# Pool-engine ordering around the per-head query copies and clears (`queries_now`, `clear_queries`) in the attention and MoE kernel

A Trainium2 kernel in raw Bass, reviewed for correctness before it was run.

## The reference

~~~python
import numpy as np
import jax
import jax.numpy as jnp
def _softmax(x, axis=-1):
    return jax.nn.softmax(x, axis=axis)
def _gelu(x):
    return jax.nn.gelu(x, approximate=True)
def _silu(x):
    return jax.nn.silu(x)
def _sigmoid(x):
    return jax.nn.sigmoid(x)
def _layernorm(x, axis=-1, eps=1e-05):
    m = jnp.mean(x, axis=axis, keepdims=True)
    v = jnp.var(x, axis=axis, keepdims=True)
    return (x - m) / jnp.sqrt(v + eps)
def _scatter_add(tgt, idx, src, axis=0):
    return tgt.at[idx].add(src)
def _segment_sum(src, seg, n):
    return jax.ops.segment_sum(src, seg, n)
kernel_name = 'mk_xattn_ffn_d1_seqx_r4_293de5'
def setup_inputs(seed: int=0):
    np.random.seed(seed)
    _w = jnp.asarray
    def _rec_inputs():
        import jax
        import jax.numpy as jnp
        _rk = jax.random.key(seed)
        x = 7.22e-05 + 1 * jax.random.normal(jax.random.fold_in(_rk, 1), (2, 512, 512), jnp.float32)
        _lenS = 512 - jax.random.randint(jax.random.fold_in(_rk, 7), (2,), 0, max(1, 512 // 4) + 1, jnp.int32)
        _lenS2 = 1024 - jax.random.randint(jax.random.fold_in(_rk, 8), (2,), 0, max(1, 1024 // 4) + 1, jnp.int32)
        _ctx_2048P = jax.random.normal(jax.random.fold_in(_rk, 11), (2, 16, 512), jnp.float32)
        _ctx_2048c = jax.random.dirichlet(jax.random.fold_in(_rk, 511), 0.3 * jnp.ones((16,), jnp.float32), (2, 1024))
        _ctx_2048t = jnp.einsum('bsk,bkd->bsd', _ctx_2048c, _ctx_2048P)
        _ctx_2048t = _ctx_2048t * jax.lax.rsqrt(jnp.mean(jnp.square(_ctx_2048t)) + 1e-12) * 0.953939
        ctx_2048 = -0.000514642 + 1.00011 * (_ctx_2048t + 0.3 * jax.random.normal(jax.random.fold_in(_rk, 611), (2, 1024, 512), jnp.float32))
        return (x, ctx_2048)
    x, ctx_2048 = _rec_inputs()
    def _L0_xattn_setup():
        import jax, jax.numpy as jnp
        import numpy as np
        D_MODEL = 512
        NUM_HEADS = 16
        HEAD_DIM = D_MODEL // NUM_HEADS
        def _fq_sym(x, axis):
            s = jnp.max(jnp.abs(x), axis=axis, keepdims=True) / 127.0
            s = jnp.maximum(s, 1e-08)
            q = jnp.clip(jnp.round(x / s), -127.0, 127.0) * s
            return x + jax.lax.stop_gradient(q - x)
        def _fq_unsigned(x, axis):
            s = jnp.max(x, axis=axis, keepdims=True) / 255.0
            s = jnp.maximum(s, 1e-08)
            q = jnp.clip(jnp.round(x / s), 0.0, 255.0) * s
            return x + jax.lax.stop_gradient(q - x)
        key = jax.random.key(seed)
        ks = jax.random.split(key, 8)
        B, N, M, C = (2, 512, 128, D_MODEL)
        return {'x': jax.random.normal(ks[0], (B, N, C), jnp.float32), 'cond': jax.random.normal(ks[1], (B, M, C), jnp.float32), 'Wq': jax.random.normal(ks[2], (C, C), jnp.float32) * 0.02, 'bq': jnp.zeros((C,), jnp.float32), 'Wkv': jax.random.normal(ks[3], (C, 2 * C), jnp.float32) * 0.02, 'bkv': jnp.zeros((2 * C,), jnp.float32), 'Wp': jax.random.normal(ks[4], (C, C), jnp.float32) * 0.02, 'bp': jnp.zeros((C,), jnp.float32)}
    _L0_xattn_all = _L0_xattn_setup()
    _L0_xattn_in = {k: v for k, v in _L0_xattn_all.items() if k in ('Wq', 'bq', 'Wkv', 'bkv', 'Wp', 'bp')}
    del _L0_xattn_all
    def _L0_ffn_setup():
        import jax, jax.numpy as jnp
        import numpy as np
        GOLDEN_CENTER = 1.0 / np.e
        GOLDEN_LOWER = 0.5 - np.log(4.0 / 3.0)
        GOLDEN_UPPER = 0.5
        def _golden_weights(x, Wr, temperature):
            inh = jax.nn.sigmoid(x @ Wr / temperature)
            in_zone = (inh >= GOLDEN_LOWER) & (inh <= GOLDEN_UPPER)
            distance = jnp.abs(inh - GOLDEN_CENTER)
            weights = jnp.exp(-distance / 0.1) * in_zone.astype(x.dtype)
            wsum = jnp.sum(weights, axis=-1, keepdims=True)
            no_expert = wsum < 1e-08
            fb = jnp.exp(-distance / 0.3)
            _, top2 = jax.lax.top_k(fb, 2)
            fb_mask = jnp.sum(jax.nn.one_hot(top2, weights.shape[-1], dtype=x.dtype), axis=-2)
            fb_w = fb * fb_mask
            fb_w = fb_w / jnp.maximum(jnp.sum(fb_w, axis=-1, keepdims=True), 1e-08)
            weights = jnp.where(no_expert, fb_w, weights)
            weights = weights / jnp.maximum(jnp.sum(weights, axis=-1, keepdims=True), 1e-08)
            return weights
        key = jax.random.key(seed)
        ks = jax.random.split(key, 5)
        B, T, D, E, F = (2, 512, 512, 8, 512)
        s_in = 1.0 / np.sqrt(D)
        s_f = 1.0 / np.sqrt(F)
        return {'x': jax.random.normal(ks[0], (B, T, D), dtype=jnp.float32), 'Wg': jax.random.normal(ks[1], (E, D, F), dtype=jnp.float32) * s_in, 'Wu': jax.random.normal(ks[2], (E, D, F), dtype=jnp.float32) * s_in, 'Wd': jax.random.normal(ks[3], (E, F, D), dtype=jnp.float32) * s_f, 'Wr': jax.random.normal(ks[4], (D, E), dtype=jnp.float32) * s_in, 'temperature': jnp.ones((1,), dtype=jnp.float32)}
    _L0_ffn_all = _L0_ffn_setup()
    _L0_ffn_in = {k: v for k, v in _L0_ffn_all.items() if k in ('Wg', 'Wu', 'Wd', 'Wr', 'temperature')}
    del _L0_ffn_all
    return {'x': x, 'ctx_2048': ctx_2048, 'L0_xattn_Wq': _L0_xattn_in['Wq'], 'L0_xattn_bq': _L0_xattn_in['bq'], 'L0_xattn_Wkv': _L0_xattn_in['Wkv'], 'L0_xattn_bkv': _L0_xattn_in['bkv'], 'L0_xattn_Wp': _L0_xattn_in['Wp'], 'L0_xattn_bp': _L0_xattn_in['bp'], 'L0_ffn_Wg': _L0_ffn_in['Wg'], 'L0_ffn_Wu': _L0_ffn_in['Wu'], 'L0_ffn_Wd': _L0_ffn_in['Wd'], 'L0_ffn_Wr': _L0_ffn_in['Wr'], 'L0_ffn_temperature': _L0_ffn_in['temperature']}
def reference(x, ctx_2048, L0_xattn_Wq, L0_xattn_bq, L0_xattn_Wkv, L0_xattn_bkv, L0_xattn_Wp, L0_xattn_bp, L0_ffn_Wg, L0_ffn_Wu, L0_ffn_Wd, L0_ffn_Wr, L0_ffn_temperature):
    import jax
    import jax.numpy as jnp
    def _L0_xattn_ref(x, cond, Wq, bq, Wkv, bkv, Wp, bp):
        import jax, jax.numpy as jnp
        import numpy as np
        D_MODEL = 512
        NUM_HEADS = 16
        HEAD_DIM = D_MODEL // NUM_HEADS
        def _fq_sym(x, axis):
            s = jnp.max(jnp.abs(x), axis=axis, keepdims=True) / 127.0
            s = jnp.maximum(s, 1e-08)
            q = jnp.clip(jnp.round(x / s), -127.0, 127.0) * s
            return x + jax.lax.stop_gradient(q - x)
        def _fq_unsigned(x, axis):
            s = jnp.max(x, axis=axis, keepdims=True) / 255.0
            s = jnp.maximum(s, 1e-08)
            q = jnp.clip(jnp.round(x / s), 0.0, 255.0) * s
            return x + jax.lax.stop_gradient(q - x)
        B, N, C = x.shape
        H, hd = (NUM_HEADS, HEAD_DIM)
        q = (x @ Wq + bq).reshape(1, B * N, H, hd)
        kv = (cond @ Wkv + bkv).reshape(1, -1, 2, H, hd)
        k, v = (kv[:, :, 0], kv[:, :, 1])
        scale = 1.0 / np.sqrt(hd).astype(np.float32)
        q = jnp.transpose(q * scale, (0, 2, 1, 3))
        k = jnp.transpose(k, (0, 2, 1, 3))
        v = jnp.transpose(v, (0, 2, 1, 3))
        q = _fq_sym(q, axis=-1)
        k = _fq_sym(k, axis=-1)
        v = _fq_sym(v, axis=2)
        attn = jnp.einsum('bhqd,bhkd->bhqk', q, k)
        attn = jax.nn.softmax(attn.astype(jnp.float32), axis=-1)
        attn = _fq_unsigned(attn, axis=-1)
        out = jnp.einsum('bhqk,bhkd->bhqd', attn, v)
        out = jnp.transpose(out, (0, 2, 1, 3)).reshape(B, N, C)
        return out @ Wp + bp
    def _L0_ffn_ref(x, Wg, Wu, Wd, Wr, temperature):
        import jax, jax.numpy as jnp
        import numpy as np
        GOLDEN_CENTER = 1.0 / np.e
        GOLDEN_LOWER = 0.5 - np.log(4.0 / 3.0)
        GOLDEN_UPPER = 0.5
        def _golden_weights(x, Wr, temperature):
            inh = jax.nn.sigmoid(x @ Wr / temperature)
            in_zone = (inh >= GOLDEN_LOWER) & (inh <= GOLDEN_UPPER)
            distance = jnp.abs(inh - GOLDEN_CENTER)
            weights = jnp.exp(-distance / 0.1) * in_zone.astype(x.dtype)
            wsum = jnp.sum(weights, axis=-1, keepdims=True)
            no_expert = wsum < 1e-08
            fb = jnp.exp(-distance / 0.3)
            _, top2 = jax.lax.top_k(fb, 2)
            fb_mask = jnp.sum(jax.nn.one_hot(top2, weights.shape[-1], dtype=x.dtype), axis=-2)
            fb_w = fb * fb_mask
            fb_w = fb_w / jnp.maximum(jnp.sum(fb_w, axis=-1, keepdims=True), 1e-08)
            weights = jnp.where(no_expert, fb_w, weights)
            weights = weights / jnp.maximum(jnp.sum(weights, axis=-1, keepdims=True), 1e-08)
            return weights
        weights = _golden_weights(x, Wr, temperature)
        gate = jnp.einsum('btd,edf->betf', x, Wg)
        up = jnp.einsum('btd,edf->betf', x, Wu)
        h = jax.nn.silu(gate) * up
        e_out = jnp.einsum('betf,efd->betd', h, Wd)
        out = jnp.einsum('bte,betd->btd', weights, e_out)
        return out
    x = x + _L0_xattn_ref(_layernorm(x, axis=-1), ctx_2048, L0_xattn_Wq, L0_xattn_bq, L0_xattn_Wkv, L0_xattn_bkv, L0_xattn_Wp, L0_xattn_bp)
    x = x + _L0_ffn_ref(_layernorm(x, axis=-1), L0_ffn_Wg, L0_ffn_Wu, L0_ffn_Wd, L0_ffn_Wr, L0_ffn_temperature)
    return x
_drawn_inputs = setup_inputs
def setup_inputs(seed=0):
    import zlib
    import numpy as np
    out = dict(_drawn_inputs(seed))
    spreads = {'L0_xattn_bq': (0.0, 0.46), 'L0_xattn_bkv': (0.0, 0.1), 'L0_xattn_bp': (0.0, 0.1)}
    factors = {}
    for name, (base, spread) in spreads.items():
        noise = np.random.default_rng([zlib.crc32(name.encode()), seed]).standard_normal(out[name].shape)
        drawn = base * np.exp(spread * noise) if base else spread * noise
        out[name] = jnp.asarray(drawn.astype(out[name].dtype))
    for name, factor in factors.items():
        out[name] = (out[name] * factor).astype(out[name].dtype)
    return out
~~~

## The kernel before

This version failed with a data race:

~~~text
RaceCondition: Serialization hazard (Pool instruction with Q7 core 0 reading SBUF partitions 64-79 then Pool instruction with Q7 core 4 reading SBUF partitions 64-79): the earlier instruction is Pool instruction #79 and engine Pool is only synchronized with Pool instructions through #75 when the current instruction issues; two Q7 cores both reading, or both writing, the same 16 SBUF partitions at the same time can corrupt data and hang the Pool engine (seen on trn2 hardware). Make the Pool engine wait for the earlier instruction's completion before it issues the current one.
Earlier instruction:
I-1005 :  PL TensorCopy out=[dt.float16@work_set+1789056:[[27648, 64], [256, 4], [1, 128]]] in=[dt.float16@query_region_set+524288:[[8192, 64], [1024, 4], [1, 128]]]  update:S[q_now_ready]++1
Current instruction:
I-1007 :  PL TensorScalarPtr wait:S[wp_hi]>=4 out=[dt.float32@spare_set+10240:[[12288, 128], [1, 512]]] in=[dt.float32@spare_set+10240:[[12288, 128], [1, 512]], dt.float32@v_fold_set:[[4, 128], [1, 1]]] op0=AluOpType.mult reverse0=False op1=AluOpType.bypass reverse1=False apply_transpose=False is_tensor_scalar_addr=False is_scalar_tensor_tensor=False is_tensor_tensor_scan=False negate_second_output=False  update:S[pool_step]++1
~~~

Parts that the change does not touch are left out, as marked.

~~~python
import concourse.bass as bass
from concourse import mybir
from contextlib import ExitStack
import numpy as np
F32, F16, BF16 = mybir.dt.float32, mybir.dt.float16, mybir.dt.bfloat16
I16, I32 = mybir.dt.int16, mybir.dt.int32
ALU = mybir.AluOpType
ACT = mybir.ActivationFunctionType
AX = mybir.AxisListType
P = 128
T, S, D = 1024, 2048, 512
H, HD = 16, 32
HQ = 8
E, F = 8, 512
HALF = T // 2
DK = D // P
QT, KT = T // P, S // P
SG = S // 512
WS = 64.0
PS = 2.0 ** 14
SUBNORMAL = 2.0 ** 24
Q_BANKS = (4, 5, 7, 3)
LN255 = float(np.log(255.0))
HALVES = (slice(0, 2), slice(2, 4))
PASSES = ((0, 0), (0, 1), (1, 0))
LN_EPS = 1e-5
RSQRT_GUESS = 0x5F3759DF
GOLDEN_CENTER = float(1.0 / np.e)
GOLDEN_LOWER = float(0.5 - np.log(4.0 / 3.0))
GOLDEN_UPPER = 0.5
class Steps:
    def __init__(self, engine, sem, base=0, passed=None):
        self.engine, self.sem, self.base, self.n, self.passed = engine, sem, base, 0, passed
    def mark(self, instruction):
        self.n += 1
# ... lines 36 to 39 left out
    def link(self, instruction):
        self.mark(instruction)
        self.engine.wait_ge(self.sem, self.base + self.n)
        if self.passed:
            self.passed()
def before(k, n):
    return max(k - n, 0) if isinstance(k, int) else k - n
def xattn_moe(nc, A_x, A_ctx, A_wq, A_bq, A_wkv, A_bkv, A_wp, A_bp, A_wg, A_wu, A_wd, A_wr, A_temp, out):
# ... lines 48 to 51 left out
    x1_rows = nc.dram_tensor("x1_rows", (T, 2 * D), F16, kind="Internal").ap()
    w_rows = [w.rearrange("e (c p) n -> e p c n", p=P) for w in (A_wg, A_wu, A_wd)]
    ctx = ExitStack()
    with ctx:
        def sb(name, shape, dt=F32):
            return ctx.enter_context(nc.sbuf_tensor(name, shape, dt))
        def sem(name):
            return ctx.enter_context(nc.semaphore(name))
# ... lines 60 to 167 left out
        psum = ctx.enter_context(nc.psum_tensor("psum", [P, 8, 512], F32))
# ... lines 169 to 196 left out
        att_hi, x1_normed, x1_hi, x1_cut = sem("att_hi"), sem("x1_normed"), sem("x1_hi"), sem("x1_cut")
        q_cleared = sem("q_cleared")
        q_now_ready, x1_stats, pool_passed = (sem(n) for n in ("q_now_ready", "x1_stats", "pool_passed"))
        deviation_ready = sem("deviation_ready")
        logits_full = sem("logits_full")
# ... lines 202 to 213 left out
        y_ready = [sem(f"y_ready{b}") for b in range(2)]
        y_added = [sem(f"y_added{t}") for t in range(DK)]
        rows_stored = sem("rows_stored")
        stored, sp_passed = sem("stored"), sem("sp_passed")
        block = ctx.enter_context(nc.Block())
        @block.sync
        def _(sp):
            def passed():
                sp.sem_inc(sp_passed, 1)
            def load_ctx(g):
                sp.dma_start(ctx_raw, ctx_g[bass.ds(g, 1)].rearrange("a p s d -> (a p) s d")).then_inc(ctx_in, 16)
            load_ctx(0)
            with nc.allow_non_contiguous_dma("small constants"):
                for row in (0, 32):
                    sp.dma_start(bias_raw[row:row + 1, 0, :], A_bkv[0:D].unsqueeze(0)).then_inc(bias_in, 16)
                    sp.dma_start(bias_raw[row:row + 1, 1, :], A_bq.unsqueeze(0)).then_inc(bias_in, 16)
                sp.dma_start(wkv_raw[:, :, 0:D], wkv_v[:, :, 0:D]).then_inc(wkv_in[0], 16)
                sp.dma_start(bv_col[:, :], A_bkv[D:2 * D].rearrange("(m p) -> p m", p=P)).then_inc(small_in, 16)
                sp.dma_start(wkv_raw[:, :, D:2 * D], wkv_v[:, :, D:2 * D]).then_inc(wkv_in[1], 16)
            def transpose_ctx(g):
                for t in range(DK):
                    if t in (0, DK // 2):
                        sp.wait_ge(ctx_cut, 2 * g + t // 2 + 1)
                        passed()
                    sp.dma_start_transpose(ctx_T[:, bass.ds(g, 1), t].rearrange("p a k t -> p (a k) t"),
                                           ctx_hl[:, t].rearrange("p l d -> p (l d)")).then_inc(ctxT_in[t], 16)
            def transpose_keys(i, b):
                sp.wait_ge(k_cut_ready[b], i + 1)
                passed()
                sp.dma_start_transpose(key_parts[:, :, bass.ds(i * 2 * P + b * P, P)], k_cut[b].rearrange("p h r d -> p (h r d)")
                                       ).then_inc(kT_in[b], 16)
            def transpose_x(j):
                sp.wait_ge(x_cut, j + 1)
                passed()
                sp.dma_start_transpose(tok_T[:, :, bass.ds(j * P, P)], x_hl.rearrange("p l d -> p (l d)")).then_inc(xT_in, 16)
            def key_pair(i):
                transpose_keys(i, 0)
                transpose_keys(i, 1)
                transpose_x(i)
            transpose_ctx(0)
            with nc.allow_non_contiguous_dma("small constants"):
                sp.dma_start(bp_all, A_bp.partition_broadcast(P)).then_inc(small_in, 16)
                sp.dma_start(temp[:, :], A_temp.partition_broadcast(P)).then_inc(small_in, 16)
                sp.dma_start(wr_raw[:, :, :], A_wr.rearrange("(c p) e -> p c e", p=P)).then_inc(small_in, 16)
            for n in range(2):
                half = slice(n * QT // 2, (n + 1) * QT // 2)
                sp.dma_start(resid[:, half, :], x_t[:, half, :]).then_inc(x_in[n], 16)
                if n == 0:
                    load_ctx(1)
            sp.dma_start(wp_raw, A_wp.rearrange("(c p) n -> p c n", p=P)).then_inc(wp_in, 16)
            with sp.Fori(0, SG - 2) as g:
                transpose_ctx(g + 1)
                key_pair(2 * g)
                load_ctx(g + 2)
                key_pair(2 * g + 1)
            transpose_ctx(SG - 1)
            for n in range(DK):
                key_pair(2 * SG - DK + n)
                if n == 0:
                    sp.dma_start(wq_raw, A_wq.rearrange("(c p) n -> p c n", p=P)).then_inc(wq_in, 16)
            for b in range(2):
                sp.wait_ge(kT_in[b], 16 * KT // 2)
            sp.wait_ge(xT_in, 16 * QT)
            sp.wait_ge(x_biased, QT)
            with sp.Fori(0, QT // 2) as i:
                for b in range(2):
                    sp.wait_ge(q_cut_ready[b], i + 1)
                    passed()
                    sp.dma_start_transpose(q_int[:, :, bass.ds(i * 2 * P + b * P, P)], q_cut[b].rearrange("p h r d -> p (h r d)")
                                           ).then_inc(qT_in[b], 16)
                sp.wait_ge(v_halved, i + 1)
                passed()
                sp.dma_start_transpose(v_int[:, :, bass.ds(i * P, P)], v_T_int[:, bass.ds(i, 1), :].rearrange("p a k -> p (a k)")
                                       ).then_inc(vT_in, 16)
            sp.wait_ge(vT_in, 16 * DK)
            def load_weights(k, e, matrices=range(3)):
                for m in matrices:
                    sp.wait_ge(w_ready[m], k)
                    passed()
                    src = w_rows[m][bass.ds(e, 1)].rearrange("a p c n -> (a p) c n")
                    sp.dma_start(w_raw[m], src).then_inc(w_in[m], 16)
            def transpose_attention(j):
                sp.wait_ge(att_cut, j + 1)
                passed()
                sp.dma_start_transpose(att_T, att_hl.rearrange("p l d -> p (l d)")).then_inc(attT_in, 16)
            def store_rows(j):
                sp.wait_ge(x1_cut, j + 1)
                passed()
                rows = x1_hl.rearrange("p l d -> p (l d)")
                sp.dma_start_transpose(tok_T[:, :, bass.ds(j * P, P)], rows).then_inc(x1T_in, 16)
                sp.dma_start(x1_rows[bass.ds(j * P, P), :], rows).then_inc(rows_stored, 16)
                sp.dma_start(out_rows[bass.ds(j * P, P), :], x1).then_inc(stored, 16)
            def transpose_tile(i, first, after_rows):
                for h in range(H):
                    u = H * i + h
                    sp.wait_ge(exp_done, u + 1)
                    passed()
                    if not first or h >= 4:
                        sp.wait_ge(pv_done, u - 3)
                        passed()
                    sp.dma_start_transpose(p_T[h % 4], p_bits[h % 4]).then_inc(probsT_in[h % 4], 16)
                    if first and h in (9, 11, 13):
                        sp.wait_ge(v_rounded, DK)
                        load_weights(0, 0, [(h - 9) // 2])
                    if h == 2 and after_rows:
                        store_rows(i - 2)
                    if h == 3 and not first:
                        transpose_attention(i - 1)
            transpose_tile(0, True, False)
            transpose_tile(1, False, False)
            with sp.Fori(2, QT) as i:
                transpose_tile(i, False, True)
            store_rows(QT - 2)
            transpose_attention(QT - 1)
            store_rows(QT - 1)
            def transpose_selected(i, par):
                for t in range(DK):
                    sp.wait_ge(gathered[par][t], 16 * i + 16)
                    if t == 0:
                        sp.wait_ge(up_full, DK * before(2 * i + par, 1))
                    passed()
                    sp.dma_start_transpose(x_sel_T[par][:, t], x_sel[par][:, t, :]).then_inc(selT_in[par], 16)
            def experts(k0):
                i0 = k0 // 2
                if k0:
                    load_weights(k0, 0)
                load_weights(k0 + 1, 1)
                transpose_selected(i0, 0)
                with sp.Fori(0, E // 2 - 1) as i:
                    transpose_selected(i + i0, 1)
                    load_weights(2 * i + 2 + k0, 2 * i + 2)
                    transpose_selected(i + 1 + i0, 0)
                    load_weights(2 * i + 3 + k0, 2 * i + 3)
                transpose_selected(E // 2 - 1 + i0, 1)
            experts(0)
            sp.wait_ge(n_ready, 1)
            with sp.If(sp.value_load(n_max[0:1, 0:1], min_val=0, max_val=T) > HALF):
                experts(E)
            sp.wait_ge(rows_stored, 16 * QT)
            sp.wait_ge(stored, 16 * QT)
        @block.gpsimd
        def _(pool):
            def passed():
                pool.sem_inc(pool_passed, 1)
            own = Steps(pool, pool_step)
            nc.gpsimd.memset(ln255[:, :], LN255).then_inc(const_ready, 1)
            own.mark(nc.gpsimd.memset(bias_one[:, :], 0.0))
            own.link(nc.gpsimd.memset(bias_hl[:, :, :], 0.0))
            for row in (0, 32):
                own.link(nc.gpsimd.memset(bias_one[row:row + 1, :], 1.0))
            pool.sem_inc(const_ready, 2)
            for n in range(HALF // P):
                own.link(nc.gpsimd.iota(scratch[:, :].bitcast(I32), pattern=[[1, P]], base=n * P, channel_multiplier=0))
                own.link(nc.gpsimd.tensor_copy(slot_row[:, n * P:n * P + P], scratch[:, :].bitcast(I32)))
            nc.gpsimd.iota(token[:, 0, :], pattern=[[P, QT]], base=0, channel_multiplier=1).then_inc(tri_ready, 1)
            nc.gpsimd.iota(token[:, 1, :], pattern=[[P, QT]], base=0, channel_multiplier=0).then_inc(tri_ready, 1)
            nc.gpsimd.iota(token[:, 2, :], pattern=[[0, QT]], base=0, channel_multiplier=1).then_inc(tri_ready, 1)
            own.link(nc.gpsimd.memset(scratch[:, :], 1.0))
            own.link(nc.gpsimd.tensor_copy(ones[:, :], scratch[:, :]))
            own.link(nc.gpsimd.affine_select(out=scratch[:, :], in_=scratch[:, :], compare_op=ALU.is_gt, fill=0.0,
                                             base=0, pattern=[[1, P]], channel_multiplier=-1))
            nc.gpsimd.tensor_copy(earlier[:, :], scratch[:, :]).then_inc(tri_ready, 1)
            own.link(nc.gpsimd.memset(lower_tri[:, :, :], 1.0))
            nc.gpsimd.affine_select(out=lower_tri[:, :, :], in_=lower_tri[:, :, :], compare_op=ALU.is_gt, fill=0.0,
                                    base=0, pattern=[[1, E], [-1, E]], channel_multiplier=0).then_inc(tri_ready, 1)
            def rsqrt_steps(own, var, y, t):
                own.link(nc.gpsimd.tensor_scalar(var, var, LN_EPS, None, ALU.add))
                own.link(nc.gpsimd.tensor_scalar(y.bitcast(I32), var.bitcast(I32), -0.5, float(RSQRT_GUESS), ALU.mult, ALU.add))
                for _ in range(3):
                    own.link(nc.gpsimd.tensor_tensor(t, y, y, ALU.mult))
                    own.link(nc.gpsimd.tensor_tensor(t, t, var, ALU.mult))
                    own.link(nc.gpsimd.tensor_scalar(t, t, -0.5, 1.5, ALU.mult, ALU.add))
                    own.link(nc.gpsimd.tensor_tensor(y, y, t, ALU.mult))
            def row(j):
                return resid[:, bass.ds(j, 1), :].rearrange("p a d -> p (a d)")
            def keys_low(j):
                for b in range(2):
                    pool.wait_ge(k_hi, 2 * j + b + 1)
                    nc.gpsimd.tensor_tensor(k_cut[b][:, :, 1, :], k_deq[b], k_cut[b][:, :, 0, :], ALU.subtract
                                            ).then_inc(k_cut_ready[b], 1)
            def x_low(j):
                pool.wait_ge(x_hi, j + 1)
                nc.gpsimd.tensor_tensor(x_hl[:, 1, :], x_norm, x_hl[:, 0, :], ALU.subtract).then_inc(x_cut, 1)
                nc.gpsimd.tensor_tensor(row(j), row(j), bp_all, ALU.add).then_inc(x_biased, 1)
            keys_low(0)
            pool.wait_ge(ln_summed, 1)
            own.mark(nc.gpsimd.tensor_copy(ln_mean[:, :], ln_mv[:, :, 0]))
            own.link(nc.gpsimd.tensor_copy(ln_a[:, :], ln_mv[:, :, 1]))
            rsqrt_steps(own, ln_a[:, :], ln_rstd[:, :], ln_b[:, :])
            pool.sem_inc(ln_ready, 1)
            pool.wait_ge(small_in, 64)
            x_low(0)
            with pool.Fori(1, QT) as j:
                keys_low(j)
                x_low(j)
            def queries_now(i, second):
                pairs = slice(DK * second, DK * second + DK)
                for parity in range(2):
                    rows = slice(64 * parity, 64 * parity + 64)
                    nc.gpsimd.tensor_copy(q_now[second][rows, parity:HQ:2, :], q_int[rows, pairs, bass.ds(i * P, P)]).then_inc(q_now_ready, 1)
            def clear_queries(own, second):
                for parity in range(2):
                    rows = slice(64 - 64 * parity, 128 - 64 * parity)
                    nc.gpsimd.memset(q_now[second][rows, parity:HQ:2, :], 0.0).then_inc(q_cleared, 1)
            norm_steps = 15
            def attention_lo(j):
                pool.wait_ge(att_hi, j + 1)
                nc.gpsimd.tensor_tensor(att_hl[:, 1, :], att, att_hl[:, 0, :], ALU.subtract).then_inc(att_cut, 1)
            def add_rows(j):
                for half in range(2):
                    columns = slice(256 * half, 256 * half + 256)
                    pool.wait_ge(proj_out, 2 * j + half + 1)
                    passed()
                    nc.gpsimd.tensor_tensor(x1[:, columns], x1[:, columns], row(j)[:, columns], ALU.add).then_inc(x1_added, 1)
            def deviation(j):
                add_rows(j)
                pool.wait_ge(x1_stats, j + 1)
                passed()
                own = Steps(pool, pool_step, norm_base + norm_steps * j, passed)
                own.link(nc.gpsimd.tensor_copy(ln1_var[:, :], ln1_mv[:, 1:2]))
                rsqrt_steps(own, ln1_var[:, :], ln1_y[:, :], ln1_t[:, :])
                assert own.n == norm_steps
            def normalise(j):
                deviation(j)
                nc.gpsimd.tensor_scalar(x1_norm, x1, ln1_mv[:, 0:1], ln1_y[:, :], ALU.subtract, ALU.mult).then_inc(x1_normed, 1)
                pool.wait_ge(x1_hi, j + 1)
                nc.gpsimd.tensor_tensor(x1_hl[:, 1, :], x1_norm, x1_hl[:, 0, :], ALU.subtract).then_inc(x1_cut, 1)
            def next_queries(i, second):
                pool.wait_ge(scores_full, 2 * H * (i - 1) + H * (1 + second))
                passed()
                queries_now(i, second)
            pool.wait_ge(wq_ready, 1)
            pool.wait_ge(qT_in[0], 16)
            clear_queries(own, 0)
            queries_now(0, 0)
            own.base, own.n = own.base + own.n, 0
            pool.wait_ge(wp_hi, DK)
            for c in range(DK):
                own.link(nc.gpsimd.tensor_scalar(wp_raw[:, c, :], wp_raw[:, c, :], v_fold[:, c:c + 1], None, ALU.mult))
                nc.gpsimd.tensor_tensor(wp_hl[:, 1, c, :], wp_raw[:, c, :], wp_hl[:, 0, c, :], ALU.subtract).then_inc(wp_ready, 1)
            for b in range(2):
                pool.wait_ge(qT_in[b], 16 * QT // 2)
            pool.wait_ge(q_full, QT)
            clear_queries(own, 1)
            queries_now(0, 1)
            next_queries(1, 0)
            norm_base = own.base + own.n
            with pool.Fori(0, QT - 2) as j:
                next_queries(j + 1, 1)
                attention_lo(j)
                next_queries(j + 2, 0)
                normalise(j)
            next_queries(QT - 1, 1)
            attention_lo(QT - 2)
            deviation(QT - 2)
            pool.sem_inc(deviation_ready, 1)
            def gather(i, par):
                k = 2 * i + par
                pool.wait_ge(slots_ready, k + 1)
                pool.wait_ge(selT_in[par], 64 * i)
                passed()
                for t in range(DK):
                    nc.gpsimd.indirect_dma_start(
                        x_sel[par][:, t, :], None, x1_rows, bass.IndirectOffsetOnAxis(ap=slot_tok[par][:, t:t + 1], axis=0)
                    ).then_inc(gathered[par][t], 16)
            def scatter(i, par):
                k = 2 * i + par
                for t in range(DK):
                    pool.wait_ge(y_ready[t % 2], 2 * k + t // 2 + 1)
                    if t == 0:
                        for other in y_added:
                            pool.wait_ge(other, 16 * k)
                    passed()
                    nc.gpsimd.indirect_dma_start(
                        out_rows, bass.IndirectOffsetOnAxis(ap=slot_tok[par][:, t:t + 1], axis=0), y_out[:, t, :], None,
                        compute_op=ALU.add).then_inc(y_added[t], 16)
            def experts(k0):
                i0 = k0 // 2
                gather(i0, 0)
                with pool.Fori(0, E // 2 - 1) as i:
                    gather(i + i0, 1)
                    scatter(i + i0, 0)
                    gather(i + 1 + i0, 0)
                    scatter(i + i0, 1)
                last = E // 2 - 1 + i0
                gather(last, 1)
                scatter(last, 0)
                scatter(last, 1)
                for t in range(DK):
                    pool.wait_ge(y_added[t], 16 * (k0 + E))
            pool.wait_ge(rows_stored, 16 * QT)
            pool.wait_ge(stored, 16 * QT)
            experts(0)
            pool.wait_ge(n_ready, 1)
            with pool.If(pool.value_load(n_max[0:1, 0:1], min_val=0, max_val=T) > HALF):
                experts(E)
        @block.scalar
        def _(act):
            def ctx_high(g):
                act.wait_ge(ctx_in, 16 * g + 16)
                for t in range(DK):
                    act.wait_ge(ctxT_in[t], 16 * g)
                act.sem_inc(act_passed, 1)
                for half in HALVES:
                    nc.scalar.activation(ctx_hl[:, half, 0, :], ctx_raw[:, half, :], ACT.Copy).then_inc(ctx_hi, 1)
            def wkv_high(n):
                act.wait_ge(wkv_in[n], 16)
                part = slice(n * D, (n + 1) * D)
                for half in HALVES:
                    nc.scalar.activation(wkv_hl[:, 0, half, part], wkv_raw[:, half, part], ACT.Copy, scale=WS).then_inc(wkv_hi, 1)
            ctx_high(0)
            act.wait_ge(const_ready, 3)
            act.wait_ge(bias_in, 64)
            nc.scalar.activation(bias_hl[0:1, :, :], bias_raw[0:1, :, :], ACT.Copy, scale=WS).then_inc(bias_cut, 1)
            wkv_high(0)
            nc.scalar.activation(bias_hi[32:33, :, :], bias_raw[32:33, :, :], ACT.Copy, scale=WS).then_inc(bias_cut, 1)
            wkv_high(1)
            act.wait_ge(small_in, 64)
            def key_group(g, following):
                for t in range(DK):
                    b = t % 2
                    act.wait_ge(k_deq_ready, 4 * g + t + 1)
                    act.wait_ge(kT_in[b], 32 * g + 16 * (t // 2))
                    nc.scalar.activation(k_cut[b][:, :, 0, :], k_deq[b], ACT.Copy).then_inc(k_hi, 1)
                    act.wait_ge(v_full, 4 * g + t + 1)
                    nc.scalar.activation(v_T[:, t, bass.ds(g * 512, 512)], bank(2 + b), ACT.Identity,
                                         bias=bv_col[:, t:t + 1], scale=1.0 / WS).then_inc(v_out[b], 1)
                    if b:
                        j = 2 * g + t // 2
                        act.wait_ge(x_norm_ready, j + 1)
                        act.wait_ge(xT_in, 16 * j)
                        nc.scalar.activation(x_hl[:, 0, :], x_norm, ACT.Copy).then_inc(x_hi, 1)
                    if t == 0 and following:
                        ctx_high(g + 1)
            with act.Fori(0, SG - 1) as g:
                key_group(g, True)
            act.wait_ge(wq_in, 16)
            nc.scalar.activation(wq_hl[:, 0], wq_raw, ACT.Copy, scale=WS).then_inc(wq_hi, 1)
            key_group(SG - 1, False)
            act.wait_ge(v_scaled, 2)
            act.wait_ge(wp_in, 16)
            with act.Fori(0, QT // 2) as i:
                nc.scalar.activation(v_i16[:, bass.ds(i, 1), :].rearrange("p a k -> p (a k)"),
                                     v_T[:, bass.ds(i, 1), :].rearrange("p a k -> p (a k)"), ACT.Copy,
                                     scale=v_rstep[:, bass.ds(i, 1)]).then_inc(v_rounded, 1)
                nc.scalar.activation(wp_hl[:, 0, bass.ds(i, 1), :].rearrange("p a n -> p (a n)"),
                                     wp_raw[:, bass.ds(i, 1), :].rearrange("p a n -> p (a n)"), ACT.Copy,
                                     scale=v_fold[:, bass.ds(i, 1)]).then_inc(wp_hi, 1)
                for b in range(2):
                    act.wait_ge(q_out[b], i + 1)
                    act.wait_ge(qT_in[b], 16 * i)
                    nc.scalar.activation(q_cut[b], q_i16[b].unsqueeze(2).to_broadcast([P, H, 2, HD]), ACT.Copy
                                         ).then_inc(q_cut_ready[b], 1)
            def cut_weights(k, par, m):
                act.wait_ge(w_in[m], 16 * k + 16)
                nc.scalar.activation(w_hl[par][m][:, 0], w_raw[m], ACT.Copy, scale=WS).then_inc(w_hi[m], 1)
            def cut_attention(j):
                act.wait_ge(att_ready, 2 * j + 2)
                nc.scalar.activation(att_hl[:, 0, :], att, ACT.Copy).then_inc(att_hi, 1)
            def cut_rows(j):
                act.wait_ge(x1_normed, j + 1)
                act.wait_ge(x1T_in, 16 * j)
                act.wait_ge(rows_stored, 16 * j)
                nc.scalar.activation(x1_hl[:, 0, :], x1_norm, ACT.Copy).then_inc(x1_hi, 1)
            def take_projection(j, half):
                if half == 0:
                    act.wait_ge(stored, 16 * j)
                act.wait_ge(proj_full, 2 * j + half + 1)
                nc.scalar.activation(x1[:, 256 * half:256 * half + 256], bank(7)[:, 256:512], ACT.Copy, scale=1.0 / PS).then_inc(proj_out, 1)
            def attention_tile(i, first, after_rows):
                for h in range(H):
                    u = H * i + h
                    act.wait_ge(bias_made, u + 1)
                    if not first or h >= 4:
                        act.wait_ge(probsT_in[h % 4], 64 * i + 16 * (h // 4))
                    nc.scalar.activation(p_int[h % 4], staged[h % 2], ACT.Exp, bias=exp_bias[:, h % 2:h % 2 + 1], scale=-1.0,
                                         accum_out=p_sum[:, h:h + 1]).then_inc(exp_done, 1)
                    if h == 1 and after_rows:
                        cut_rows(i - 2)
                    if h == 3 and not first:
                        cut_attention(i - 1)
                    if h in (8, 12) and not first:
                        take_projection(i - 1, h // 12)
            attention_tile(0, True, False)
            attention_tile(1, False, False)
            with act.Fori(2, QT) as i:
                attention_tile(i, False, True)
            act.wait_ge(exp_done, H * QT)
            cut_weights(0, 0, 0)
            cut_rows(QT - 2)
            cut_attention(QT - 1)
            cut_weights(0, 0, 1)
            act.wait_ge(wp_ready, DK)
            cut_weights(0, 0, 2)
            cut_rows(QT - 1)
            act.wait_ge(logits_full, 1)
            nc.scalar.activation(g_inh[:, :, :], bank(2)[:, 0:QT * E].rearrange("p (t e) -> p t e", t=QT), ACT.Exp,
                                 scale=r_temp[:, 0:1]).then_inc(neg_exp, 1)
            act.wait_ge(dist_ready, 1)
            nc.scalar.activation(g_fb[:, :, :], g_dist[:, :, :], ACT.Exp, scale=-1.0 / 0.3).then_inc(dist_exp, 1)
            nc.scalar.activation(g_w[:, :, :], g_dist[:, :, :], ACT.Exp, scale=-1.0 / 0.1).then_inc(dist_exp, 1)
            def expert(i, par, following):
                k = 2 * i + par
                def hidden_hi(f):
                    act.wait_ge(hidden_ready[f % 2], 2 * k + f // 2 + 1)
# ... lines 619 to 981 left out
        def _(pe):
# ... lines 983 to 1060 left out
            def scores(i, h, first):
                u = H * i + h
                if h % (H // 2) == 0:
                    pe.wait_ge(q_now_ready, 4 * i + 2 * (h // (H // 2)) + 2)
                if first and h % HQ == 0:
                    pe.wait_ge(q_cleared, 2 * (h // HQ) + 2)
                if first and h == 0:
                    for b in range(2):
# ... lines 1069 to 1164 left out
_INS = ['x', 'ctx_2048', 'L0_xattn_Wq', 'L0_xattn_bq', 'L0_xattn_Wkv', 'L0_xattn_bkv', 'L0_xattn_Wp', 'L0_xattn_bp',
        'L0_ffn_Wg', 'L0_ffn_Wu', 'L0_ffn_Wd', 'L0_ffn_Wr', 'L0_ffn_temperature']
def kernel(**inputs):
# ... lines 1168 to 1173 left out
    for name in _INS:
        a = _np.ascontiguousarray(inputs[name])
        arrays[f"in_{name}_dram"] = a
        args.append(nc.dram_tensor(f"in_{name}_dram", a.shape, _mybir.dt.from_np(a.dtype), kind="ExternalInput").ap())
    out = nc.dram_tensor("out_0_dram", (2, 512, 512), _mybir.dt.float32, kind="ExternalOutput").ap()
# ... lines 1179 to 1182 left out
~~~

## The change

The query copies and zero fills each touch half the partitions, and the Q7 cores of those that start at partition 64 do not line up with those of full-width Pool instructions. The change makes the Pool engine wait for each half-width copy through `q_now_ready` and for each half-width memset through `q_cleared` before it issues anything further. The copy's wait is followed by a `passed()` increment, as elsewhere in the attention loop. No data path or arithmetic changes.

~~~diff
--- before.py
+++ after.py
@@ -410,12 +410,15 @@
                 pairs = slice(DK * second, DK * second + DK)
                 for parity in range(2):
                     rows = slice(64 * parity, 64 * parity + 64)
                     nc.gpsimd.tensor_copy(q_now[second][rows, parity:HQ:2, :], q_int[rows, pairs, bass.ds(i * P, P)]).then_inc(q_now_ready, 1)
+                    pool.wait_ge(q_now_ready, 4 * i + 2 * second + parity + 1)
+                    passed()
             def clear_queries(own, second):
                 for parity in range(2):
                     rows = slice(64 - 64 * parity, 128 - 64 * parity)
                     nc.gpsimd.memset(q_now[second][rows, parity:HQ:2, :], 0.0).then_inc(q_cleared, 1)
+                    pool.wait_ge(q_cleared, 2 * second + parity + 1)
             norm_steps = 15
             def attention_lo(j):
                 pool.wait_ge(att_hi, j + 1)
                 nc.gpsimd.tensor_tensor(att_hl[:, 1, :], att, att_hl[:, 0, :], ALU.subtract).then_inc(att_cut, 1)
~~~

## The check

The check is the build for the chip, then a run in the instruction-level simulator with its race detector on. The run must end, and the outputs must be finite and agree with the reference within bounds. The ways it can end:

A. it passes
B. a data race: two accesses to the same memory (SBUF, PSUM or DRAM) that nothing orders, a PSUM bank conflict among them
C. a semaphore race: a wait that different increments can meet, or an increment or clear that is not ordered with a wait and can change what the wait sees
D. deadlock or hang: instructions wait on each other for ever, whether the build finds the cycle, the simulator stops, or the run times out
E. NaN or inf turns up in an output or on the way
F. wrong values: finite, but they differ from the reference by more than the check allows
G. a read of memory that was never written or still holds another tile's data, or an access out of bounds
H. the build refuses the kernel: no space, an operand or instruction that the hardware rules do not allow, or a check of the builder such as low-precision accumulation
I. the chip stops the program with an error

## The review, before the run

**The rule at stake.** The reported hazard concerns two different Q7 cores reading, or writing, the same 16 partitions without a Pool wait or an explicit drain between them. The addresses do not matter. The report shows that a 64-row instruction starting at partition 64 runs on cores from 0 up, while a 128-row instruction gives partitions 64-79 to core 4. The GPSIMD page of the Trainium skill says in general that consecutive Pool instructions are not a barrier between cores. Both orders therefore need a wait or an explicit drain: offset then full, and full then offset.

**Counts of `q_now_ready`.** Calls run (0,0), (0,1), (1,0), then in the loop (j+1,1), (j+2,0), and at the end (7,1). The wait value `4 * i + 2 * second + parity + 1` gives 1,2; 3,4; 5,6; then 7,8 and 9,10 for j=0; and finally 31,32. Each equals the number of increments issued so far, so there is no hang and no early pass.

**Counts of `q_cleared`.** The waits are 1,2 and then 3,4, also exact. The PE's existing waits on both semaphores keep their meaning.

**`pool_passed`.** It gains 32 increments. No visible code waits on it, and `sp_passed` already counts far higher. This looks safe.

**Offset then full, the reported pair.** The copy at rows 64-127 is now followed by a wait for 2, so the `wp_raw` `tensor_scalar` issues after it has completed. Closed.

**Full then offset in `queries_now`.** Parity 0 covers rows 0-63, where the cores match a full-width instruction. The wait after it synchronises Pool through that copy and everything before it. Only then does parity 1 touch rows 64-127. This covers the loop too, where the unwaited `x1_hl` subtract of `normalise(j)` precedes the next `next_queries`. Closed.

**Full then offset in `clear_queries(own, 0)`.** Parity 0 here is `slice(64 - 64 * parity, 128 - 64 * parity)`, that is rows 64-127 first. The preceding full-width instruction is the last `x_biased` add. SP waits `sp.wait_ge(x_biased, QT)` before the query transposes, and Pool waits `qT_in[0]`, so the order is transitive. The old report agrees: synchronised through #75, followed by two memsets and two copies ending at #79. Closed.

**Full then offset in `clear_queries(own, 1)`.** This place deserves the least trust. Just before it, the `wp` loop ends with
`nc.gpsimd.tensor_tensor(wp_hl[:, 1, c, :], ...).then_inc(wp_ready, 1)`.
For c=3 this writes all 128 partitions, and core 4 writes 64-79. Pool's own link covers only the `tensor_scalar` before it.

The next Pool instruction is the memset of `q_now[1]` rows 64-127, where core 0 writes 64-79. The waits between them are `qT_in[b] >= 64` and `q_full >= 8`. `qT_in` comes from SP transposes that depend on ACT's `q_cut_ready` and on `v_halved`. ACT's loop waits only on `q_out` and `qT_in`, and its `wp_ready` wait comes after attention. `q_full` is the PE's query projection, which has no reason to wait for the folded output-projection weights.

Nothing visible carries completion of the c=3 subtract back to Pool. The waits added inside `clear_queries` come after each memset, so the first memset has no barrier in front of it. A `pool.wait_ge(wp_ready, DK)` before this call, or clearing the low rows first, would supply one.

Simulated time is unlikely to excuse it. The report is phrased as synchronisation known at issue. The earlier pair was flagged although `wp_hi >= 4` arrives three ACT trips after the first `qT_in[0]`.

**Other startup memsets.** The row-32 memset of `bias_one` is linked before and after. Safe.

**Numerics, shapes, space.** The change adds only waits and semaphore increments. Values, layouts and allocation are untouched.

**What could save it.** Hidden PE or DVE code would have to wait on `wp_ready` before the last `q_full` or the transposes. That is improbable, because `wp_hl` is first needed by the projection of a finished attention tile.

Chances: A 0.08, B 0.84, C 0.02, D 0.02, E 0.01, F 0.01, G 0.005, H 0.01, I 0.005.

Forecast: B

## The result

The version failed with a data race.

~~~text
RaceCondition: Serialization hazard (Pool instruction with Q7 core 4 writing SBUF partitions 64-79 then Pool instruction with Q7 core 0 writing SBUF partitions 64-79): the earlier instruction is Pool instruction #87 and engine Pool is only synchronized with Pool instructions through #86 when the current instruction issues; two Q7 cores both reading, or both writing, the same 16 SBUF partitions at the same time can corrupt data and hang the Pool engine (seen on trn2 hardware). Make the Pool engine wait for the earlier instruction's completion before it issues the current one.
Earlier instruction:
I-1024 :  PL TensorTensor wait:S[pool_step]>=36 out=[dt.float16@work_set+24064:[[27648, 128], [1, 512]]] in=[dt.float32@spare_set+11776:[[12288, 128], [1, 512]], dt.float16@work_set+22016:[[27648, 128], [1, 512]]] op=AluOpType.subtract  update:S[wp_ready]++1
Current instruction:
I-1028 :  PL Memset wait:S[q_full]>=8 out=[dt.float16@bias_hl_set+65536:[[1024, 64], [256, 4], [1, 128]]] mode=Const constant=0  update:S[q_cleared]++1
~~~

## The repair

A later version passed the same check. Against the failing version:

~~~diff
--- before.py
+++ after.py
@@ -451,27 +451,32 @@
             queries_now(0, 0)
             own.base, own.n = own.base + own.n, 0
             pool.wait_ge(wp_hi, DK)
             for c in range(DK):
                 own.link(nc.gpsimd.tensor_scalar(wp_raw[:, c, :], wp_raw[:, c, :], v_fold[:, c:c + 1], None, ALU.mult))
                 nc.gpsimd.tensor_tensor(wp_hl[:, 1, c, :], wp_raw[:, c, :], wp_hl[:, 0, c, :], ALU.subtract).then_inc(wp_ready, 1)
             for b in range(2):
                 pool.wait_ge(qT_in[b], 16 * QT // 2)
             pool.wait_ge(q_full, QT)
+            pool.wait_ge(wp_ready, DK)
             clear_queries(own, 1)
             queries_now(0, 1)
             next_queries(1, 0)
             norm_base = own.base + own.n
             with pool.Fori(0, QT - 2) as j:
+                pool.wait_ge(x1_cut, j)
                 next_queries(j + 1, 1)
                 attention_lo(j)
+                pool.wait_ge(att_cut, j + 1)
+                passed()
                 next_queries(j + 2, 0)
                 normalise(j)
+            pool.wait_ge(x1_cut, QT - 2)
             next_queries(QT - 1, 1)
             attention_lo(QT - 2)
             deviation(QT - 2)
             pool.sem_inc(deviation_ready, 1)
             def gather(i, par):
                 k = 2 * i + par
                 pool.wait_ge(slots_ready, k + 1)
                 pool.wait_ge(selT_in[par], 64 * i)
                 passed()
~~~

## Which parts matter

Each of these was run through the same check:

- only the part of the repair at lines 460 to 460 (from `clear_queries(own, 1)`) of the failing version: passed the check
- only the part of the repair at lines 465 to 469 (from `next_queries(j + 1, 1)`) of the failing version: failed with a data race, as before

## Why

The two instructions in the message do not share bytes. One writes `work_set`, the other `bias_hl_set`. The rule is about partitions: two different Q7 cores may not both write the same 16 partitions without a Pool wait or an explicit drain between them. By the message, partitions 64-79 belong to core 4 in the 128-row instruction and to core 0 in the 64-row instruction that starts at partition 64.

**The earlier instruction.** It carries `update:S[wp_ready]++1`, so it is the subtract at the end of the `wp` loop:

`nc.gpsimd.tensor_tensor(wp_hl[:, 1, c, :], wp_raw[:, c, :], wp_hl[:, 0, c, :], ALU.subtract).then_inc(wp_ready, 1)`

The trip can be counted. `own` has taken 32 steps when `own.base, own.n = own.base + own.n, 0` runs: 16 in the constants, 2 copies of the mean and variance, and 14 in `rsqrt_steps`. The four links of the loop therefore wait for 33, 34, 35 and 36. The message shows `wait:S[pool_step]>=36`, which is c=3. The input offset agrees: 11776 is 3 × 512 past the 10240 of the first `tensor_scalar` in the previous report.

**The current instruction.** Its output starts at 65536 with a row of 1024, which is partition 64, and covers 64 partitions. That is the parity-0 memset of `clear_queries(own, 1)`, because `rows = slice(64 - 64 * parity, 128 - 64 * parity)` takes the upper half first.

**What lies between.** Pool waits for `qT_in[b]` and `q_full`. The link on the c=3 `tensor_scalar` synchronises Pool through that instruction, #86 by the message. The subtract after it is #87, and Pool never waits for its `wp_ready` increment. Neither `qT_in` nor `q_full` carries that completion back as far as the checker can follow.

The change put its waits after each memset and each copy. They order a half-width instruction before whatever follows it. The reported pair of the previous version is gone, since the check now gets past it. The pair reported now stood in the previous code too, later in program order. The waits do not order a preceding full-width instruction before the first upper-half memset.

**The repair.** `pool.wait_ge(wp_ready, DK)` before `clear_queries(own, 1)` is the cure. Only the four subtracts increment `wp_ready` in the lines shown, so reaching 4 means all four have completed before the memset issues. This is a real completion wait on the producer, not a silencing of the check. The run with that part alone passed.

The waits on `x1_cut` and `att_cut` in and after the loop have nothing to do with the failure. Alone, they left the data race as before, and the version without them passed. A reading that fits this is that `queries_now` touches rows 0-63 first, on the same cores as a full-width instruction. It then waits for that copy, which in the checker's count synchronises Pool through everything earlier before the upper half is touched.

**Not settled.** Whether clearing the lower half first would also have passed was not run. Part of the PE and Vector code is left out, so the lack of any path from `wp_ready` back to `q_full` rests on the checker's statement.

## On a chip

The tool message says that two cores writing the same 16 partitions at once can corrupt data and hang the Pool engine, and that this was seen on trn2 hardware. The GPSIMD reference of the Trainium skill supports one premise: each core starts the next Pool instruction as soon as its own share of the last one is done. It gives partitions 64-79 to core 4, so core 0 serving them in the 64-row instruction rests on the tool message. Whether these two writes would overlap in time after the `q_full` wait is not shown.

## The review in hindsight

The review was right, in the letter and in the exact pair of instructions. The deciding step was to list the transitions in both directions, offset then full and full then offset, and to look at what Pool issues just before each half-width group. That led to "The waits added inside `clear_queries` come after each memset, so the first memset has no barrier in front of it", and to the observation that `clear_queries` starts with the upper half while `queries_now` starts with the lower.

It also named the wait that later proved sufficient for the check, `pool.wait_ge(wp_ready, DK)` before the call. It closed the attention loop with the argument that the lower-half copy and its wait synchronise Pool before the upper half. The part run is consistent with this: the version without the extra loop waits passed the check. Its reading that `clear_queries(own, 0)` was safe also fits the result, since the check reported nothing there.

## What to carry to other kernels

When a wait is added after an instruction to cure a Pool core hazard, check the other side too: find the Pool instructions issued before it and what waits for their completion. A step counter that links only some instructions can leave the unlinked last one of a loop open, so compare the number synchronised with the number issued. For Pool instructions that start at a nonzero partition, compare which core serves each 16-partition group, even when the addresses are disjoint.
